# A change to a kernel

A Trainium2 kernel in raw Bass. Each change is traced through the code before it is run; then its result is given, and at the end why.

## The kernel

This version passes the check below. Parts that the changes do not touch are left out, as marked.

~~~python
from contextlib import ExitStack
import concourse.bass as bass
from concourse import mybir
F32 = mybir.dt.float32
F32R = mybir.dt.float32r
BF16 = mybir.dt.bfloat16
I32 = mybir.dt.int32
ALU = mybir.AluOpType
ACT = mybir.ActivationFunctionType
AX = mybir.AxisListType
P = 128
N = 10000
E = 5000
D = 512
H = 8
K = D // P
NT = -(-N // P)
NP = NT * P
ET = -(-E // P)
EP = ET * P
BE = 2 * P
NB = EP // BE
# ... lines 23 to 25 left out
NEG_SLOPE = 0.01
START = -1e30
WR_EDGE, W0, WR_SRC, WR_DST, WQ, WK, WV, WO = range(8)
# ... lines 29 to 34 stand in the diff
    if isinstance(count, int) and count <= 0:
        return
    eng.wait_ge(sem, count)
# ... lines 38 to 40 left out
def landed(j, s, k, ring):
    if isinstance(j, int):
        return 16 * ((j - k) // ring + 1)
    return (j - s) * (16 // ring) + 16 * ((s - k) // ring + 1)
def sweep(eng, n, lag, unroll, head, step, split=None, tail=True):
# ... lines 46 to 49 left out
    for first, last in zip(bounds, bounds[1:]):
        with eng.Fori(0, (last - first) // unroll) as i:
            for s in range(unroll):
                step(i * unroll + (first + s), s, lambda k, of=n, first=first: first < of)
# ... lines 54 to 61 left out
def gnn_kernel(nc, x, dst_in, src_in, eid_in, ea, weights, br, bv, rows, out):
    g = Shared()
    g.x, g.dst_in, g.src_in, g.eid_in, g.ea, g.weights = x, dst_in, src_in, eid_in, ea, weights
# ... lines 65 to 67 left out
    g.sdst = dram("sorted_dst", [EP + P, 1], I32)
    g.ssrc = dram("sorted_src", [EP + P, 1], I32)
    g.seid = dram("sorted_edge", [EP + P, 1], I32)
    g.dinv_table = dram("dinv_table", [NP, 1], F32)
    g.goes_row = dram("goes_row", [1, EP + 1], BF16)
    g.edge_part = dram("edge_part", [EP, D], F32)
    g.sum_table = dram("sum_table", [EP + P, D], F32)
    g.x1_table = dram("x1_table", [NP, D], F32)
    g.coef_table = dram("coef_table", [NB, H, 2 * BE], F32)
    g.msg_table = dram("msg_table", [EP + P, D], F32)
    with ExitStack() as whole:
        def sem(name, ctx=whole):
            return ctx.enter_context(nc.semaphore(name))
        def sb(ctx, name, shape, dt=F32):
            return ctx.enter_context(nc.sbuf_tensor(name, shape, dt))
        def banks(ctx, name, n=8):
# ... lines 84 to 88 left out
        g.node_in = [sem(f"node_rows_in{s}") for s in range(8)]
# ... lines 90 to 92 left out
            g.w_hi = sb(weights_only, "w_hi", [P, NW, K * D], F32R)
            g.w_lo = sb(weights_only, "w_lo", [P, NW, K * D], F32R)
# ... lines 95 to 126 left out
        g.over_lo = sb(whole, "rows_over_w_lo", [P, NW, K * D])
# ... lines 128 to 138 left out
        g.bk_row = sb(whole, "bk_row", [P, D])
        g.bv_col = sb(whole, "bv_col", [P, K])
        def w_half(to, i):
            return to[:].rearrange("p w n -> p (w n)")[:, bass.ds(i * WH, WH)]
        def load_half(eng, to, i):
            return eng.dma_start(to.rearrange("p (k n) -> p k n", k=K // 2),
                                 weights[bass.ds(i * (D // 2), D // 2), :].rearrange("(k p) n -> p k n", p=P))
        def w(half, slot, k, lo=0, n=D):
            return half[:, slot, k * D + lo:k * D + lo + n]
        def product(pe, to, left, right, first, last, onto=False):
            pe.matmul(to, left[0], right[1], start=first, stop=False, skip_group_check=onto)
            pe.matmul(to, left[1], right[0], start=False, stop=False, skip_group_check=onto)
            return pe.matmul(to, left[0], right[0], start=False, stop=last, skip_group_check=onto)
# ... lines 152 to 155 left out
        g.sb, g.sem, g.banks, g.w, g.product = sb, sem, banks, w, product
        g.w_half, g.load_half = w_half, load_half
        with ExitStack() as front:
            g.node_x = sb(front, "node_x", [P, 8, D])
            g.node_sum = sb(front, "node_sum", [P, 4, D])
# ... lines 161 to 200 left out
def prologue_stage(nc, g):
    sb, sem = g.sb, g.sem
    R = 4
    RP = 4
    PRE = 11
    LATE = 4
    with ExitStack() as ctx:
# ... lines 208 to 210 left out
        x_rows = g.node_sum
# ... lines 212 to 223 left out
        ps_x, ps_back, ps_r = ps[2:4], ps[4:6], ps[6:8]
# ... lines 225 to 241 left out
        r_mm, part_ok, part_out = sem("edge_part_in_psum"), sem("edge_part_ready"), [sem(f"edge_part_out{s}") for s in range(RP)]
        g.part_out, g.part_mm = part_out, r_mm
        g.bias_step = sem("bias_step")
        deg_step = sem("dst_degree_step")
        g.row_ok, g.part_ok = row_ok, part_ok
        RUNS, ENDS, CARRIED, CARRY_TURNED, COUNTED, TURNED, DEGREES, ROOTS, DINV_DST = 2, 4, 5, 6, 7, 8, 9, 10, 11
        w_in = g.w_in = [sem(f"weights_in{s}") for s in range(5)]
        w_hi_ok, w_lo_ok = g.w_hi_ok, g.w_lo_ok = sem("weights_high"), sem("weights_low")
        def by_k(row):
            return row.rearrange("p (k e) -> p k e", k=K)
# ... lines 252 to 265 stand in the diff
            g.load_half(sp, g.w_half(g.over_lo, i), i).then_inc(w_in[i // 2], 16)
        def store_part(t):
            sp.wait_ge(part_ok, t + 1)
            sp.dma_start(g.edge_part[t * P:(t + 1) * P, :], part[:, t % RP, :]).then_inc(part_out[t % RP], 16)
# ... lines 270 to 272 left out
        for i in range(2):
            sp.dma_start(ix.flat[:, i, :], g.dst_in[i:i + EP, :].rearrange("(t p) c -> t (p c)", p=P)).then_inc(checked_in, 16)
        for to, of in ((g.sdst, g.dst_in), (g.ssrc, g.src_in), (g.seid, g.eid_in)):
# ... lines 276 to 280 left out
        for i, (of, o) in enumerate(((g.sdst, 0), (g.ssrc, 0), (g.seid, 0), (g.sdst, 1))):
            sp.dma_start(ix.flat_s[:, i, :], of[o:o + EP, :].rearrange("(t p) c -> t (p c)", p=P)).then_inc(flat_in, 16)
# ... lines 283 to 285 left out
        sp.dma_start(g.bv_col[:], g.bv.rearrange("(k p) -> p k", p=P), allow_slow_non_contiguous=True).then_inc(const_in, 16)
        sp.dma_start(g.b_row[:], g.rows[0:1, :].to_broadcast([P, D])).then_inc(const_in, 16)
        sp.dma_start(g.bk_row[:], g.rows[2:3, :].to_broadcast([P, D])).then_inc(const_in, 16)
        sp.wait_ge(start_ok, 2)
        sp.dma_start(g.goes_row[0:1, 0:1], ix.same[0:1, P:P + 1]).then_inc(row_in, 16)
        sp.dma_start(g.goes_row[0:1, 1:EP + 1].rearrange("a (t p) -> (a t) p", p=P), ix.same[:, 0:P]).then_inc(row_in, 16)
# ... lines 292 to 295 left out
        sp.dma_start(g.goes_flat[:], g.goes_row[0:1, 0:EP].rearrange("a (t p) -> (a t) p", p=P)).then_inc(goes_in, 16)
        sp.dma_start(g.goes_on[:], g.goes_row[0:1, 0:EP].to_broadcast([P, EP])).then_inc(goes_in, 16)
# ... lines 298 to 304 left out
        sp.dma_start(g.sum_table[EP:EP + P, :], ix.zero[:]).then_inc(stored, 16)
        sp.dma_start(g.msg_table[EP:EP + P, :], ix.zero[:]).then_inc(stored, 16)
# ... lines 307 to 328 left out
        for j in range(NB + 1):
            one, two = first_and_second(j)
# ... lines 331 to 357 left out
    def scalar_program(act):
        def weights_high(i):
# ... lines 360 to 363 left out
            nc.scalar.copy(g.w_half(g.w_hi, i), g.w_half(g.over_lo, i)).then_inc(w_hi_ok, 1)
        def high(t):
            act.wait_ge(ea_in[t % R], 16 * (t // R + 1))
            wait(act, r_mm, t - R + 1)
            nc.scalar.copy(ea_hi[:, t % R, :, :], ea_cols[:, t % R, :, :]).then_inc(ea_hi_ok, 1)
        def part_rows(t):
            act.wait_ge(r_mm, t + 1)
            wait(act, part_out[t % RP], 16 * (t // RP))
            nc.scalar.copy(part[:, t % RP, :], ps_r[t % 2][:]).then_inc(part_ok, 1)
# ... lines 373 to 382 left out
        for i in range(2):
            g.load_half(act, g.w_half(g.over_lo, i), i).then_inc(w_in[(0, 4)[i]], 16)
            act.dma_start(ea_tile(i), g.ea[i * P:(i + 1) * P, :]).then_inc(ea_in[i], 16)
# ... lines 386 to 421 left out
        for j in range(NB + 1):
            one, two = first_and_second(j)
            next_one, next_two = first_and_second(j + 1)
            if j == NB:
                first, second, third, fourth = ahead(j)
# ... lines 427 to 451 left out
    def gpsimd_program(pool):
# ... lines 453 to 466 left out
        nc.gpsimd.iota(ix.none_at[:], [[0, NT]], base=EP, channel_multiplier=1, allow_small_or_imprecise_dtypes=True).then_inc(const_ok, 1)
# ... lines 468 to 470 left out
        with pool.If(flag > 0):
            pool.wait_ge(copied, 48)
            nc.gpsimd.dma_start(ix.dst_row[:], g.dst_in[0:EP, :].rearrange("e c -> (e c)").unsqueeze(0).to_broadcast([P, EP])).then_inc(count_in, 16)
            for i, of in enumerate((g.dst_in, g.src_in, g.eid_in)):
                nc.gpsimd.dma_start(ix.cols[:, i, :], of[0:EP, :].rearrange("(t p) c -> p (t c)", p=P), allow_slow_non_contiguous=True).then_inc(count_in, 16)
            nc.gpsimd.iota(ix.place_row[:], [[1, EP]], base=0, channel_multiplier=0, allow_small_or_imprecise_dtypes=True).then_inc(counted, 1)
# ... lines 477 to 501 left out
    def tensor_program(pe):
# ... lines 503 to 507 left out
        def edge_part(t):
            if t == 0:
                pe.wait_ge(w_lo_ok, 1)
            pe.wait_ge(ea_lo_ok, t + 1)
            wait(pe, part_ok, t - 1)
            for k in range(K):
                if t == 0 and k == 2:
                    turn_tables()
                    pe.wait_ge(w_lo_ok, 2)
                mm = g.product(pe, ps_r[t % 2][:], [h[:, t % R, k, :] for h in (ea_hi, ea_lo)],
                               [g.w(h, WR_EDGE, k) for h in (g.w_hi, g.w_lo)], k == 0, k == K - 1)
            mm.then_inc(r_mm, 1)
# ... lines 520 to 540 left out
        for t in range(ET):
            mm = pe.matmul(ps_back[0][:, 0:NT], ix.hot_low[:, t, :], ix.hot_high[:, t, :], start=t == 0, stop=t == ET - 1)
        mm.then_inc(index_step, 1)
# ... lines 544 to 560 left out
        for j in range(NB + 1):
            one, two = first_and_second(j)
            next_one, next_two = first_and_second(j + 1)
            if j == NB:
                first, second, third, fourth = ahead(j)
# ... lines 566 to 582 left out
    def vector_program(dve):
# ... lines 584 to 589 left out
        def weights_low(i):
            dve.wait_ge(w_hi_ok, i + 1)
            v.tensor_tensor(g.w_half(g.w_lo, i), g.w_half(g.over_lo, i), g.w_half(g.w_hi, i).bitcast(F32), ALU.subtract).then_inc(w_lo_ok, 1)
        def low(t):
            dve.wait_ge(ea_hi_ok, t + 1)
            v.tensor_tensor(ea_lo[:, t % R, :, :], ea_cols[:, t % R, :, :], ea_hi[:, t % R, :, :].bitcast(F32), ALU.subtract).then_inc(ea_lo_ok, 1)
# ... lines 596 to 682 left out
        then(v.tensor_tensor(b, a, ps_x[1][:, 0:NT], ALU.subtract))
        then(v.scalar_tensor_tensor(c, ps_x[0][:, 0:NT], -1.0, b, ALU.add, ALU.add))
        then(v.tensor_tensor(e, ix.none_at[:], c, ALU.subtract))
# ... lines 686 to 706 left out
        for j in range(NB + 1):
# ... lines 708 to 718 left out
            if j + 2 < EARLY:
                weights_low(j + 2)
    return sync_program, scalar_program, gpsimd_program, tensor_program, vector_program
def node_stage(nc, g):
    sb, sem = g.sb, g.sem
    with ExitStack() as ctx:
# ... lines 725 to 727 left out
        xr, rn = g.node_x, g.node_sum
# ... lines 729 to 731 left out
        z = sb(ctx, "node_z", [P, 2, D])
        y = sb(ctx, "node_y", [P, RY, D])
        x1 = sb(ctx, "node_x1", [P, RY, D])
# ... lines 735 to 740 stand in the diff
        FIRST_PIECE = 16
        AFTER_PIECES = FIRST_PIECE + (2 * NW - EARLY) * WH // PIECE
        def has_piece(j):
            return not isinstance(j, int) or FIRST_PIECE <= j < AFTER_PIECES
        def piece(half, j):
            return half[:].rearrange("p w n -> p (w n)")[:, bass.ds((j - FIRST_PIECE) * PIECE + EARLY * WH, PIECE)]
        b_in = g.const_in
        open_ok, seed_ok = sem("banks_written"), sem("node_bias_in_psum")
        g.open_ok = open_ok
        x_in, rn_in = g.node_in, g.sum_in
        agg_ok = sem("node_agg_ok")
# ... lines 752 to 757 stand in the diff
        def by_k(row):
            return row.rearrange("p (k e) -> p k e", k=K)
    def sync_program(sp):
        def load_later(i):
            g.load_half(sp, g.w_half(g.over_lo, i + EARLY), i + EARLY).then_inc(later_in, 16)
        def step(j, s, on):
            if isinstance(j, int) and j == 11:
                load_later(0)
            if s == 0 and not (isinstance(j, int) and (j < FIRST_PIECE or j + 8 >= AFTER_PIECES)):
                sp.wait_ge(later_in, (j - FIRST_PIECE) * 2 + 16)
                load_later((j - FIRST_PIECE) // 8 + 1)
            if on(0) and not (isinstance(j, int) and j < RX):
                wait(sp, y_ok, j - RX + 1)
                sp.dma_start(xr[:, s, :], g.x[bass.ds(j * P, P), :]).then_inc(x_in[s], 16)
            if on(10):
                q = (s - 10) % RY
                sp.wait_ge(x1_ok, j - 9)
# ... lines 775 to 780 stand in the diff
        for j in range(-2, NT + 6):
            i = j - 6
            if i >= 0:
                pool.wait_ge(leaky_ok, i + 1)
# ... lines 785 to 794 left out
    def scalar_program(act):
        def step(j, s, on):
            if on(6):
# ... lines 798 to 804 stand in the diff
            if on(4):
                h = s % 2
                act.wait_ge(turned, j - 3)
                wait(act, mm_ok, j - 5)
                nc.scalar.copy(g_hi[:, h, :, :], by_k(ps_t[h][:])).then_inc(hi_ok, 1)
            if has_piece(j):
                if s == 0:
                    act.wait_ge(later_in, (j - FIRST_PIECE) * 2 + 16)
                nc.scalar.copy(piece(g.w_hi, j), piece(g.over_lo, j)).then_inc(g.w_hi_ok, 1)
# ... lines 814 to 817 left out
            if on(3):
                if isinstance(j, int) and j == 3:
                    act.wait_ge(b_in, 64)
                    act.wait_ge(open_ok, 4)
                wait(act, leaky_ok, j - 6)
                nc.scalar.copy(ps_o[(s - 3) % 4][:], g.b_row[:]).then_inc(seed_ok, 1)
# ... lines 824 to 827 left out
                nc.scalar.activation(x1[:, q, :], y[:, q, :], ACT.Identity, bias=mv[:, q, 3:4], scale=mv[:, q, 2:3]).then_inc(x1_ok, 1)
        sweep(act, NT, 10, 8, 16, step)
# ... lines 830 to 842 stand in the diff
            if on(4):
                h = s % 2
                dve.wait_ge(hi_ok, j - 3)
                v.tensor_tensor(g_lo[:, h, :, :], by_k(ps_t[h][:]), g_hi[:, h, :, :].bitcast(F32), ALU.subtract).then_inc(lo_ok, 1)
            if on(6):
                h = s % 2
                dve.wait_ge(z_ok, j - 5)
                v.scalar_tensor_tensor(z[:, h, :], ps_o[(s - 6) % 4][:], NEG_SLOPE, z[:, h, :], ALU.mult, ALU.max).then_inc(leaky_ok, 1)
# ... lines 851 to 871 left out
            if has_piece(j):
                dve.wait_ge(g.w_hi_ok, j - FIRST_PIECE + EARLY + 1)
                v.tensor_tensor(piece(g.w_lo, j), piece(g.over_lo, j), piece(g.w_hi, j).bitcast(F32), ALU.subtract).then_inc(g.w_lo_ok, 1)
        sweep(dve, NT, 9, 8, 16, step)
# ... lines 876 to 882 stand in the diff
            if on(5):
                q = (s - 5) % 2
                to = ps_o[(s - 5) % 4][:]
                pe.wait_ge(lo_ok, j - 4)
                pe.wait_ge(seed_ok, j - 4)
                for k in range(K):
                    mm = g.product(pe, to, [h[:, q, k, :] for h in (g_hi, g_lo)],
                                   [g.w(h, W0, k) for h in (g.w_hi, g.w_lo)], False, k == K - 1, onto=True)
                mm.then_inc(mm_ok, 1)
            if on(3):
# ... lines 893 to 898 left out
                if isinstance(j, int) and j == 3:
# ... lines 900 to 902 left out
def edge_stage(nc, g):
    sb, sem = g.sb, g.sem
    SN = 4
    with ExitStack() as ctx:
# ... lines 907 to 910 left out
        vt = sb(ctx, "v_turned", [P, 2, K, BE])
        both = sb(ctx, "dst_rows_and_msg", [P, 2, D])
        k_rows = sb(ctx, "k_rows", [P, 2, D])
        expo = sb(ctx, "expo", [H, 2, BE])
        total = sb(ctx, "total", [H, 2, BE + 1])
        coef = sb(ctx, "coef_all", [P, K, 2, BE])
# ... lines 917 to 920 left out
        goes_b = sb(ctx, "goes_b", [H, 2, BE], BF16)
        start_b = sb(ctx, "start_b", [H, BE])
        top = sb(ctx, "top", [H, 2, BE + 1])
        node = sb(ctx, "node_rows", [P, SN, D])
        bq_row = sb(ctx, "bq_row", [P, D])
# ... lines 926 to 931 stand in the diff
        xt = [h[:, W0, :].rearrange("p (o k e) -> p o k e", o=2, k=K) for h in (g.w_hi, g.w_lo)]
        rt = [h[:, WR_EDGE, 0:K * BE].rearrange("p (k e) -> p k e", k=K) for h in (g.w_hi, g.w_lo)]
        st = [h[:, WR_EDGE, K * BE:].rearrange("p (k e) -> p k e", k=K) for h in (g.w_hi, g.w_lo)]
        def two(banks):
            return [b[:].rearrange("p (m e) -> p m e", m=2) for b in banks]
        const_in, init_ok = g.const_in, sem("edge_init")
        idx_ok, again_idx = sem("edge_idx_ok"), sem("again_idx_ok")
        rows_in = [sem(f"rows_in{s}") for s in range(2)]
        again_in = [sem(f"again_in{s}") for s in range(2)]
# ... lines 941 to 947 stand in the diff
        v_mm, v_ok = sem("v_product"), sem("v_ok")
        qk_ok, score_ok, a_t = sem("qk_multiplied"), sem("score_ok"), sem("score_turned")
# ... lines 950 to 959 left out
        node_in = sem("node_in")
# ... lines 961 to 966 left out
        wide = ps_t + ps_r
# ... lines 968 to 970 left out
        late_o = [ps_o, ps_qk, ps_o]
        def nodes_up_to(b):
            return min(SN * (b + 1), NT) if isinstance(b, int) else SN * (b + 1)
        def n_nodes(i):
# ... lines 975 to 980 stand in the diff
                    sp.wait_ge(u_ok, 2 * (j - 4) + q + 1)
                    sp.dma_start(g.msg_table[bass.ds((j - 4) * BE + q * P, P), :], both[:, q, :]).then_inc(u_out[q], 16)
            if on(0):
                if isinstance(j, int) and j == 0:
# ... lines 985 to 987 left out
                sp.dma_start(goes_b[:, s, :], g.goes_row[0:1, bass.ds(j * BE, BE)].to_broadcast([H, BE])).then_inc(goes_in[s], 16)
            if on(2):
# ... lines 990 to 994 left out
                for half in range(2):
                    of = c.rearrange("(k two) n -> two k n", two=2)[half:half + 1, :, :]
                    sp.dma_start(coef[half * 64:(half + 1) * 64, :, :, :].rearrange("p k c e -> p k (c e)"),
# ... lines 998 to 1003 stand in the diff
                        continue
                    sp.dma_start(node[:, q, :], g.x1_table[bass.ds(i * P, P), :]).then_inc(node_in, 16)
        sweep(sp, NB, 4, 2, 6, step, tail=False)
        def store_u(b):
            for q in range(2):
                sp.wait_ge(u_ok, 2 * b + q + 1)
                sp.dma_start(g.msg_table[b * BE + q * P:b * BE + (q + 1) * P, :], late_u[max(b - Z + 2, 0)][:, q, :]).then_inc(u_out[q], 16)
# ... lines 1011 to 1019 left out
        for half in range(2):
            of = c.rearrange("(k two) n -> two k n", two=2)[half:half + 1, :, :]
            sp.dma_start(coef[half * 64:(half + 1) * 64, :, :, :].rearrange("p k c e -> p k (c e)"), of.to_broadcast([64, K, 2 * BE])).then_inc(coef_in, 16)
# ... lines 1023 to 1033 left out
    def gpsimd_program(pool):
        def gather(j, s, q):
            t = 2 * j + q
            first = isinstance(j, int) and j < 2
            if not (isinstance(j, int) and j == 0):
                if q == 0 and not first:
                    pool.wait_ge(part_in[(s - 1) % 2], 2 * landed(j, s, 1, 2))
                pool.wait_ge(turned, 4 * (j - 1) + 3 + q)
            if not first:
                nc.gpsimd.tensor_copy(idx[:, q, :], g.edge_idx[:, bass.ds(t, 1), 0:3].rearrange("p t c -> p (t c)")).then_inc(idx_ok, 1)
                wait_alone(pool, idx_ok, t - 3, g.passed)
            for o in range(2):
                at = g.edge_idx[:, t, 1 + o:2 + o] if first else idx[:, q, 1 + o:2 + o]
                nc.gpsimd.indirect_dma_start(out=rows[:, q, o, :], out_offset=None, in_=g.x1_table,
# ... lines 1048 to 1053 stand in the diff
            nc.gpsimd.indirect_dma_start(out=part[:, s, q, :], out_offset=None, in_=g.edge_part,
                                         in_offset=bass.IndirectOffsetOnAxis(ap=at, axis=0)).then_inc(part_in[s], 16)
        for r, out in enumerate(g.x1_out):
# ... lines 1057 to 1066 left out
        def step(j, s, on):
            if on(0):
                if not (isinstance(j, int) and j == 0):
# ... lines 1070 to 1095 left out
        sweep(pool, NB, 4, 2, 6, step, tail=False)
# ... lines 1097 to 1102 left out
        def take_node_squares(b, dst_squares):
            for i in range(SN * b, nodes_up_to(b)):
# ... lines 1105 to 1108 left out
                nc.gpsimd.tensor_tensor(g.sum_xx[n, :], g.sum_xx[n, :], node[n, i - SN * b, :], ALU.subtract).then_inc(sq_added, 1)
# ... lines 1110 to 1139 left out
    def scalar_program(act):
        def high(j, o):
            if not (isinstance(j, int) and j == 0):
                act.wait_ge(r_mm, 2 * j) if o == 0 else act.wait_ge(q_mm, 2 * j)
            for q in range(2):
                act.wait_ge(turned, 4 * j + 2 * o + q + 1)
                nc.scalar.copy(xt[0][:, o, :, q * P:(q + 1) * P], ps_t[q][:].rearrange("p (k e) -> p k e", k=K)).then_inc(x_hi, 1)
        def r_high(b):
# ... lines 1148 to 1153 stand in the diff
                    t = 2 * (j - 4) + q
                    act.wait_ge(m_added, t + 1)
                    nc.scalar.activation(ps_o[q][:], both[:, q, :], ACT.Square).then_inc(uu_ok, 1)
                    nc.scalar.activation(again[:, q, :], again[:, q, :], ACT.Square).then_inc(xx_ok, 1)
            if on(3):
                act.wait_ge(scan_ok, K * (j - 3) + K)
                wait(act, o_mm, 2 * (j - 3))
                nc.scalar.copy(st[0], vt[:, (s - 3) % 2, :, :]).then_inc(s_hi, 1)
# ... lines 1162 to 1165 left out
            if on(2):
                act.wait_ge(gap_ok, j - 1)
                nc.scalar.activation(expo[:], expo[:], ACT.Exp, scale=float(D // H) ** -0.5).then_inc(exp_ok, 1)
                for q in range(SN):
                    i = (j - 2) * SN + q
                    act.wait_ge(x_added, i + 1)
                    r = slice(0, n_nodes(i))
# ... lines 1173 to 1178 stand in the diff
                    act.wait_ge(bias_step, BIASES)
                wait(act, s_lo, j - 2)
                for m in range(K):
                    nc.scalar.activation(vt[:, (s - 1) % 2, m, :], two(ps_r)[m // 2][:, m % 2, :], ACT.Identity, bias=g.bv_col[:, m:m + 1]).then_inc(v_ok, 1)
        sweep(act, NB, 4, 2, 6, step, tail=False)
# ... lines 1184 to 1196 left out
        def sum_high(b):
            act.wait_ge(scan_ok, K * b + K)
            act.wait_ge(o_mm, 2 * b)
            nc.scalar.copy(st[0], vt[:, b % 2, :, :]).then_inc(s_hi, 1)
        squares(Z - 3, both, again, ps_o)
# ... lines 1202 to 1208 left out
        for m in range(K):
            nc.scalar.activation(vt[:, Z % 2, m, :], two(ps_r)[m // 2][:, m % 2, :], ACT.Identity, bias=g.bv_col[:, m:m + 1]).then_inc(v_ok, 1)
# ... lines 1211 to 1213 left out
        for m in range(K):
            act.wait_ge(scan_ok, K * Z + m + 1)
            nc.scalar.copy(rt[0][:, m, :], vt[:, Z % 2, m, :]).then_inc(s_hi, 1)
        squares(Z - 1, late_u[1], late[1], late_o[1])
        squares(Z, late_u[2], late[2], late_o[2])
    def vector_program(dve):
        v = nc.vector
        def low(j, o):
            for q in range(2):
                dve.wait_ge(x_hi, 4 * j + 2 * o + q + 1)
                v.tensor_tensor(xt[1][:, o, :, q * P:(q + 1) * P], ps_t[q][:].rearrange("p (k e) -> p k e", k=K),
                                xt[0][:, o, :, q * P:(q + 1) * P].bitcast(F32), ALU.subtract).then_inc(x_lo, 1)
        def maxima(b, s):
# ... lines 1227 to 1229 left out
            v.tensor_scalar(st0, goes_b[:, s, :], 1.0, -START, ALU.subtract, ALU.mult).then_inc(mine, 1)
# ... lines 1231 to 1234 left out
            v.tensor_copy(top[:, 1 - s, 0:1], m[:, BE:BE + 1])
            v.tensor_tensor(expo[:, 0, :], m[:, 0:BE], st0, ALU.add).then_inc(mine, 1)
            dve.wait_ge(mine, MINE * b + 3)
            v.tensor_tensor(expo[:, 0, :], expo[:, 0, :], m[:, 1:], ALU.subtract)
            v.tensor_tensor(expo[:, 1, :], scores(b), m[:, 1:], ALU.subtract).then_inc(gap_ok, 1)
        def coefficients(b, s):
# ... lines 1241 to 1244 left out
            v.tensor_copy(total[:, 1 - s, 0:1], z[:, BE:BE + 1])
            v.tensor_tensor(expo[:, 0, :], expo[:, 0, :], z[:, 0:BE], ALU.mult)
            v.reciprocal(start_b[:], z[:, 1:]).then_inc(mine, 1)
            dve.wait_ge(mine, MINE * b + 5)
            v.tensor_tensor(expo[:], expo[:], start_b[:].unsqueeze(1).to_broadcast([H, 2, BE]), ALU.mult).then_inc(cp_ok, 1)
# ... lines 1250 to 1256 left out
        def keep_carry(b, s):
            dve.wait_ge(scan_ok, K * b + K)
            v.tensor_copy(carry[:], vt[:, s, :, BE - 1]).then_inc(mul_ok, 1)
# ... lines 1260 to 1264 left out
        def sum_low(b, s):
            dve.wait_ge(s_hi, b + 1)
            v.tensor_tensor(st[1], vt[:, s, :, :], st[0].bitcast(F32), ALU.subtract).then_inc(s_lo, 1)
        def add_q(b, q):
            dve.wait_ge(q_mm, 2 * b + q + 1)
            wait(dve, qk_ok, 2 * (b - 1) + q + 1)
            v.tensor_tensor(q_rows[:, q, :], ps_qk[q][:], bq_row[:], ALU.add).then_inc(q_ok, 1)
        def add_k(b, q):
            dve.wait_ge(k_mm, 2 * b + q + 1)
            v.tensor_tensor(k_rows[:, q, :], ps_qk[q][:], bk_row[:], ALU.add).then_inc(k_ok, 1)
# ... lines 1275 to 1278 left out
        def add_part(b, s):
            for q in range(2):
# ... lines 1281 to 1283 left out
                v.tensor_tensor(part[:, s, q, :], ps_r[q][:], part[:, s, q, :], ALU.add).then_inc(r_sum, 1)
        def r_low(b):
            for q in range(2):
                e = slice(q * P, (q + 1) * P)
# ... lines 1288 to 1299 stand in the diff
                    add_k(j - 2, q)
            if on(4):
                for q in range(2):
# ... lines 1303 to 1308 left out
                    v.scalar_tensor_tensor(both[:, q, :], ps_o[q][:], last, again[:, q, :], ALU.mult, ALU.add).then_inc(u_ok, 1)
                    wait(dve, m_added, t)
                    v.scalar_tensor_tensor(g.sum_y[:], ps_o[q][:], last, g.sum_y[:], ALU.mult, ALU.add).then_inc(m_added, 1)
# ... lines 1312 to 1314 left out
            if on(4):
                dve.wait_ge(sq_added, nodes_up_to(j - 3))
                for q in range(2):
# ... lines 1318 to 1320 left out
                    v.tensor_tensor(g.acc_xx[:], g.acc_xx[:], ps_o[q][:], ALU.add).then_inc(uu_added, 1)
# ... lines 1322 to 1333 left out
                coefficients(j - 2, s)
            if on(1):
                for q in range(2):
# ... lines 1337 to 1342 stand in the diff
                    dve.wait_ge(sq_ok, i + 1)
                    wait(dve, sq_added, i)
                    if q == 0:
# ... lines 1346 to 1348 left out
        sweep(dve, NB, 4, 2, 6, step, tail=False)
# ... lines 1350 to 1373 left out
        for q in range(2):
            add_rows(Z - 3, q, ps_o, again, again_in, 16 * (Z - 2), both)
            add_messages(Z - 3, q, ps_o)
# ... lines 1377 to 1379 left out
        for q in range(2):
            add_sum_squares(Z - 3, q, ps_o)
# ... lines 1382 to 1412 left out
        def last_low(m):
            dve.wait_ge(s_hi, Z + m + 1)
            v.tensor_tensor(rt[1][:, m, :], vt[:, Z % 2, m, :], rt[0][:, m, :].bitcast(F32), ALU.subtract).then_inc(s_lo, 1)
        dve.wait_ge(v_ok, K * NB)
        dve.wait_ge(mul_ok, 2 * Z)
        for m in range(K):
            to = vt[:, Z % 2, m, :]
            dve.wait_ge(coef_wide, m + 1)
            v.tensor_tensor(to, to, wide[m][:, BE:], ALU.mult).then_inc(mul_ok, 1)
            dve.wait_ge(mul_ok, 2 * Z + m + 1)
            v.tensor_tensor_scan(to, wide[m][:, 0:BE], to, carry[:, m:m + 1], ALU.mult, ALU.add).then_inc(scan_ok, 1)
# ... lines 1424 to 1435 left out
    def tensor_program(pe):
# ... lines 1437 to 1444 left out
        def by_columns(slots, parts, ms):
            n = len(slots) * K
            for m in ms:
                for i in range(n):
                    slot, k = slots[i // K], i % K
                    mm = g.product(pe, two(ps_r)[m // 2][:, m % 2, :], [g.w(h, slot, k, m * P, P) for h in (g.w_hi, g.w_lo)],
                                   parts(i // K, k), i == 0, i == n - 1)
            return mm
        def by_rows(to, left, slot):
            for k in range(K):
                mm = g.product(pe, to, left(k), [g.w(h, slot, k) for h in (g.w_hi, g.w_lo)], k == 0, k == K - 1)
            return mm
        def sources(b, q):
            for i in range(2 * K):
                o, k = i // K, i % K
                mm = g.product(pe, ps_r[q][:], [h[:, o, k, q * P:(q + 1) * P] for h in xt],
                               [g.w(h, (WR_SRC, WR_DST)[o], k) for h in (g.w_hi, g.w_lo)], i == 0, i == 2 * K - 1)
            mm.then_inc(r_mm, 1)
        def turn_r(b, s):
            for q in range(2):
                pe.wait_ge(r_sum, 2 * b + q + 1)
                for k in range(K):
                    tr = pe.transpose(ps_r[q][:, k * P:(k + 1) * P], part[:, s, q, k * P:(k + 1) * P], g.ident[:])
                tr.then_inc(r_turned, 1)
        def turn_scores(b):
            pe.wait_ge(score_ok, 2 * b + 2)
            if not (isinstance(b, int) and b == Z):
# ... lines 1472 to 1475 left out
        def messages(b, q):
# ... lines 1477 to 1481 left out
            by_rows(ps_o[q][:], lambda k: [h[:, k, q * P:(q + 1) * P] for h in st], WO).then_inc(o_mm, 1)
        def keys(b, q):
            pe.wait_ge(q_ok, 2 * b + q + 1)
            by_rows(ps_qk[q][:], lambda k: [h[:, k, q * P:(q + 1) * P] for h in rt], WK).then_inc(k_mm, 1)
        def queries(b, q):
            wait(pe, k_ok, 2 * (b - 1) + q + 1)
# ... lines 1488 to 1506 stand in the diff
            if on(2):
# ... lines 1508 to 1517 stand in the diff
            if on(3):
# ... lines 1519 to 1524 stand in the diff
                for q in range(2):
                    keys(j - 1, q)
        sweep(pe, NB, 3, 2, 6, step, tail=False)
# ... lines 1528 to 1538 left out
        by_columns([WV], left_r, range(0, 2))
        turn_scores(Z)
        by_columns([WV], left_r, range(2, K)).then_inc(v_mm, 1)
# ... lines 1542 to 1551 left out
        for q in range(2):
            by_rows(late_o[1][q][:], lambda k: [h[:, k, q * P:(q + 1) * P] for h in st], WO).then_inc(o_mm, 1)
        pe.wait_ge(uu_added, 2 * (Z - 1))
        for k in range(K):
            pe.wait_ge(s_lo, Z + k + 1)
            for q in range(2):
                mm = g.product(pe, late_o[2][q][:], [h[:, k, q * P:(q + 1) * P] for h in rt], [g.w(h, WO, k) for h in (g.w_hi, g.w_lo)], k == 0, k == K - 1)
                if k == K - 1:
                    mm.then_inc(o_mm, 1)
    return sync_program, scalar_program, gpsimd_program, tensor_program, vector_program
def finish_stage(nc, g):
    sb, sem = g.sb, g.sem
    R = 8
# ... lines 1565 to 1569 left out
    LATE = 4
# ... lines 1571 to 1654 left out
    def gpsimd_program(pool):
# ... lines 1656 to 1659 left out
        for k in range(NT + LATE):
            if k < NT:
                pool.wait_ge(u_ok, k + 1)
                nc.gpsimd.indirect_dma_start(out=u(k), out_offset=None, in_=g.msg_table,
                                             in_offset=bass.IndirectOffsetOnAxis(ap=g.last_edge[:, k:k + 1], axis=0),
                                             bounds_check=EP - 1, oob_is_err=False).then_inc(u_in[k % R], 16)
# ... lines 1666 to 1670 left out
    def tensor_program(pe):
        def write_whole(to):
            pe.matmul(to[:], g.w(g.w_hi, WO, 0, 0, P), g.w(g.w_hi, WO, 0), start=True, stop=True).then_inc(open_ok, 1)
        pe.wait_ge(g.coef_scanned, K * NB)
        for i, acc in enumerate((g.sum_y, g.acc_xx)):
            pe.wait_ge(sums_ok, i + 1)
            for k in range(K):
                mm = pe.matmul(ps[0][:, i * K + k:i * K + k + 1], acc[:, k * P:(k + 1) * P], g.ones[:, 0:1], start=True, stop=True)
        mm.then_inc(tot_ok, 1)
# ... lines 1680 to 1706 left out
    def scalar_program(act):
        def copy(j):
            i = j // 4
            act.wait_ge(x_in[i % HOMES], x_before[i % HOMES] + 16 * (i // HOMES + 1))
            wait(act, sum_ok, j - R + 1)
            nc.scalar.copy(u(j), x1(j)).then_inc(u_ok, 1)
# ... lines 1713 to 1725 left out
        nc.scalar.copy(scale_row[:], scale[:]).then_inc(wide_ok, 1)
# ... lines 1727 to 1740 left out
    def vector_program(dve):
# ... lines 1742 to 1749 left out
        v.tensor_tensor(g.acc_xx[:], g.acc_xx[:], g.sum_xx[:], ALU.subtract).then_inc(sums_ok, 1)
# ... lines 1751 to 1755 left out
        then(v.scalar_tensor_tensor(var[:], ps[0][:, K:2 * K], 1.0 / N, var[:], ALU.mult, ALU.subtract))
        v.tensor_scalar(var[:], var[:], 0.0, None, ALU.max).then_inc(var_ok, 1)
        then(v.tensor_tensor(mean[:], mean[:], consts[:, 0, :], ALU.add))
        then(v.tensor_tensor(mean[:], consts[:, 0, :], mean[:], ALU.subtract))
# ... lines 1760 to 1764 left out
        v.tensor_tensor(lo[:, 0, :], factor[:, 0, :], hi[:, 0, :].bitcast(F32), ALU.subtract).then_inc(split_ok, 1)
# ... lines 1766 to 1771 left out
        v.tensor_tensor(lo[:, 1, :], factor[:, 1, :], hi[:, 1, :].bitcast(F32), ALU.subtract).then_inc(split_ok, 1)
# ... lines 1773 to 1806 left out
def kernel(**inputs):
# ... lines 1808 to 1810 left out
    a = {k: np.asarray(v) for k, v in inputs.items()}
    def padded(rows, n, fill=0):
        to = np.full((n,) + rows.shape[1:], fill, rows.dtype)
# ... lines 1814 to 1827 stand in the diff
    }
    arrays = {f"in_{k}": np.ascontiguousarray(v) for k, v in arrays.items()}
    nc = bacc.Bacc("TRN2", target_bir_lowering=False, num_devices=1)
# ... lines 1831 to 1835 left out
~~~

## The check

Each version is built for the chip and then run in the instruction-level simulator with its race detector on. The run must end, and the outputs must be finite and agree with the reference within bounds. A version can fail by a data race, a semaphore race, a deadlock, NaN or inf, wrong values, a read of memory that it has not written, or a refusal by the build. The simulator fills memory that was never written with NaN and refuses most reads of bytes that still belong to an earlier tile.

## Change 1, to the kernel above

~~~diff
--- before.py
+++ after.py
@@ -29,6 +29,8 @@
 NW = 8
 WH = K * D // 2
 EARLY = 8
+POST = 4
+SPLIT = EARLY + (2 * NW - EARLY) * 8
 PIECE = 128
 HOMES = 12
 def wait(eng, sem, count):
@@ -252,14 +254,14 @@
         def ea_tile(s):
             return g.node_x[:, R + s, :]
         def ahead(j):
-            n = ET - PRE - LATE
-            return range(PRE + j * n // NB, PRE + (j + 1) * n // NB) if j < NB else range(ET - LATE, ET)
+            n = ET - PRE - LATE - POST
+            return range(PRE + j * n // NB, PRE + (j + 1) * n // NB) if j < NB else range(ET - LATE - POST, ET - POST)
         def first_and_second(j):
             tiles = list(ahead(j)) if j <= NB else []
             return tiles[0:1], tiles[1:2]
     def sync_program(sp):
         def load_ea(t):
-            if t < ET:
+            if t < ET - POST:
                 wait(sp, ea_lo_ok, t - R + 1)
                 sp.dma_start(ea_tile(t % R), g.ea[t * P:(t + 1) * P, :]).then_inc(ea_in[t % R], 16)
         def load_weights(i):
@@ -735,6 +737,7 @@
         stats = sb(ctx, "node_stats", [P, RY, 6])
         mv = sb(ctx, "node_mv", [P, RY, 4])
         root = sb(ctx, "node_root", [P, RY, 1])
+        g.br_wide = [sb(ctx, "edge_bias_hi", [P, K, P], F32R), sb(ctx, "edge_bias_lo", [P, K, P], F32R)]
         ps = g.ps
         ps_t, ps_o = ps[0:2], ps[4:8]
         later_in = g.later_in = sem("later_weights_in")
@@ -752,6 +755,7 @@
         turned, hi_ok, lo_ok, mm_ok = (sem(n) for n in ("node_turned", "node_high", "node_low", "node_product"))
         z_ok, leaky_ok, y_ok, stat_ok, root_ok, scale_ok, x1_ok = (sem(n) for n in (
             "node_z_ok", "node_leaky", "node_y_ok", "node_stat", "node_root_ok", "node_scale", "x1_ok"))
+        g.leaky_ok = leaky_ok
         x1_out = g.x1_out = [sem(f"x1_out{s}") for s in range(RY)]
         def by_k(row):
             return row.rearrange("p (k e) -> p k e", k=K)
@@ -775,6 +779,9 @@
                 sp.dma_start(g.x1_table[bass.ds((j - 10) * P, P), :], x1[:, q, :]).then_inc(x1_out[q], 16)
         sweep(sp, NT, 10, 8, 16, step)
         sp.wait_ge(b_in, 64)
+        for t in range(ET - POST, ET):
+            sp.wait_ge(g.part_ok, t + 1)
+            sp.dma_start(g.edge_part[t * P:(t + 1) * P, :], g.node_sum[:, t - (ET - POST), :]).then_inc(g.part_out[t % len(g.part_out)], 16)
         for s in range(RY):
             sp.wait_ge(x1_out[s], 16 * ((NT - 1 - s) // RY + 1))
     def gpsimd_program(pool):
@@ -798,7 +805,7 @@
                 q = (s - 6) % 2
                 if isinstance(j, int) and j == 6:
                     for out in g.part_out:
-                        act.wait_ge(out, 16 * ET // len(g.part_out))
+                        act.wait_ge(out, 16 * (ET - POST) // len(g.part_out))
                 act.wait_ge(mm_ok, j - 5)
                 wait(act, y_ok, j - 7)
                 nc.scalar.copy(z[:, q, :], ps_o[(s - 6) % 4][:]).then_inc(z_ok, 1)
@@ -830,13 +837,12 @@
     def vector_program(dve):
         v = nc.vector
         def split_edge_bias():
-            dve.wait_ge(g.part_mm, ET)
             dve.wait_ge(b_in, 64)
             br_wide = g.br_col[:].unsqueeze(2).to_broadcast([P, K, P])
-            to_hi, to_lo = (by_k(h[:, WR_EDGE, 0:K * BE])[:, :, 0:P] for h in (g.w_hi, g.w_lo))
-            v.tensor_copy(to_hi, br_wide).then_inc(g.bias_step, 1)
+            to_hi, to_lo = g.br_wide
+            v.tensor_copy(to_hi[:], br_wide).then_inc(g.bias_step, 1)
             dve.wait_ge(g.bias_step, 1)
-            v.tensor_tensor(to_lo, br_wide, to_hi.bitcast(F32), ALU.subtract).then_inc(g.bias_step, 1)
+            v.tensor_tensor(to_lo[:], br_wide, to_hi[:].bitcast(F32), ALU.subtract).then_inc(g.bias_step, 1)
         def step(j, s, on):
             if isinstance(j, int) and j == 7:
                 split_edge_bias()
@@ -876,7 +882,7 @@
     def tensor_program(pe):
         def open_banks():
             pe.wait_ge(g.row_ok, ET)
-            pe.wait_ge(g.part_ok, ET)
+            pe.wait_ge(g.part_ok, ET - POST)
             for bank in ps_o:
                 pe.matmul(bank[:], g.w(g.w_hi, W0, 0, 0, P), g.w(g.w_hi, W0, 0), start=True, stop=True).then_inc(open_ok, 1)
         def step(j, s, on):
@@ -926,6 +932,7 @@
         bk_row = g.bk_row
         ps = g.ps
         ps_r, ps_qk, ps_t, ps_o = ps[0:2], ps[2:4], ps[4:6], ps[6:8]
+        post_banks = ps_qk + ps_r
         def scores(b):
             bank = ps_t[1] if isinstance(b, int) and b == NB - 1 else ps_o[1]
             return bank[0:H, 0:BE]
@@ -941,7 +948,7 @@
         part_in = g.part_in
         goes_in = [sem(f"starts_in{s}") for s in range(2)]
         r_turned, bias_step = sem("r_turned"), g.bias_step
-        BIAS_SPLIT, BIAS_KEYS, BIAS_VALUES, BIASES = 2, 3, 4, 7
+        BIAS_SPLIT, BIAS_KEYS, BIAS_VALUES, BIASES = 2, 3, 5, 7
         turned, x_hi, x_lo = sem("x_turned"), sem("x_high"), sem("x_low")
         r_mm, r_sum, r_hi, r_lo = sem("r_product"), sem("r_summed"), sem("r_high"), sem("r_low")
         q_mm, q_ok, k_mm, k_ok = sem("q_product"), sem("q_rows_ok"), sem("k_product"), sem("k_rows_ok")
@@ -975,6 +982,9 @@
             return LAST if isinstance(i, int) and i == NT - 1 else P
     def sync_program(sp):
         sp.dma_start(bq_row[:], g.rows[1:2, :].to_broadcast([P, D])).then_inc(const_in, 16)
+        sp.wait_ge(g.part_mm, ET)
+        for i in range(2):
+            g.load_half(sp, g.w_half(g.over_lo, 2 * WO + i), 2 * NW + i).then_inc(g.later_in, 16)
         def step(j, s, on):
             if on(4):
                 for q in range(2):
@@ -998,6 +1008,8 @@
                                  of.to_broadcast([64, K, 2 * BE])).then_inc(coef_in, 16)
             if on(1):
                 wait(sp, sq_added, SN * (j - 1))
+                if isinstance(j, int) and j == 1:
+                    sp.wait_ge(bias_step, BIAS_VALUES)
                 for q in range(SN):
                     i = (j - 1) * SN + q
                     if isinstance(i, int) and i >= NT:
@@ -1048,6 +1060,9 @@
                                              in_offset=bass.IndirectOffsetOnAxis(ap=at, axis=0)).then_inc(rows_in[q], 16)
         def gather_part(j, s, q):
             first = isinstance(j, int) and j < 2
+            if q == 0 and isinstance(j, int) and j == 0:
+                for out in g.part_out:
+                    pool.wait_ge(out, 16 * ET // len(g.part_out))
             if q == 0 and not first:
                 wait_alone(pool, r_turned, 2 * (j - 1), g.passed)
             at = g.edge_idx[:, 2 * j + q, 0:1] if first else idx[:, q, 0:1]
@@ -1148,6 +1163,9 @@
             for q in range(2):
                 act.wait_ge(r_turned, 2 * b + q + 1)
                 nc.scalar.copy(rt[0][:, :, q * P:(q + 1) * P], ps_r[q][:].rearrange("p (k e) -> p k e", k=K)).then_inc(r_hi, 1)
+        for i in range(POST):
+            act.wait_ge(g.part_mm, ET - POST + i + 1)
+            nc.scalar.copy(g.node_sum[:, i, :], post_banks[i][:]).then_inc(g.part_ok, 1)
         def step(j, s, on):
             if on(4):
                 for q in range(2):
@@ -1173,6 +1191,10 @@
                     nc.scalar.activation(node[r, q, :], node[r, q, :], ACT.Square).then_inc(sq_ok, 1)
             if on(0):
                 high(j, 1)
+            if isinstance(j, int) and j == 0:
+                for i in range(2):
+                    act.wait_ge(g.later_in, 16 * (2 * NW - EARLY) + 32)
+                    nc.scalar.copy(g.w_half(g.w_hi, 2 * WO + i), g.w_half(g.over_lo, 2 * WO + i)).then_inc(g.w_hi_ok, 1)
             if on(1):
                 act.wait_ge(v_mm, j)
                 if isinstance(j, int) and j == 1:
@@ -1288,12 +1310,16 @@
                 dve.wait_ge(r_hi, 2 * b + q + 1)
                 v.tensor_tensor(rt[1][:, :, e], ps_r[q][:].rearrange("p (k e) -> p k e", k=K), rt[0][:, :, e].bitcast(F32), ALU.subtract).then_inc(r_lo, 1)
         dve.wait_ge(const_in, 80)
-        dve.wait_ge(bias_step, BIAS_VALUES)
-        v.tensor_tensor(bk_row[:], ps_qk[0][:], bk_row[:], ALU.add).then_inc(bias_step, 1)
-        for h in range(2):
-            v.tensor_tensor(g.bv_col[:, 2 * h:2 * h + 2], two(ps_r)[h][:, :, 0], g.bv_col[:, 2 * h:2 * h + 2], ALU.add).then_inc(bias_step, 1)
-        dve.wait_ge(bias_step, BIASES)
         dve.wait_ge(init_ok, 3)
+        def add_biases():
+            dve.wait_ge(bias_step, BIAS_VALUES)
+            v.tensor_tensor(bk_row[:], ps_o[1][:], bk_row[:], ALU.add).then_inc(bias_step, 1)
+            v.tensor_tensor(g.bv_col[:], ps_o[0][:].rearrange("p (m e) -> p m e", m=K)[:, :, 0], g.bv_col[:], ALU.add).then_inc(bias_step, 1)
+            dve.wait_ge(bias_step, BIASES)
+        def output_weights_low():
+            for i in range(2):
+                dve.wait_ge(g.w_hi_ok, SPLIT + i + 1)
+                v.tensor_tensor(g.w_half(g.w_lo, 2 * WO + i), g.w_half(g.over_lo, 2 * WO + i), g.w_half(g.w_hi, 2 * WO + i).bitcast(F32), ALU.subtract).then_inc(g.w_lo_ok, 1)
         def step(j, s, on):
             if on(2):
                 for q in range(2):
@@ -1337,6 +1363,9 @@
                     add_q(j - 1, q)
             if on(0):
                 low(j, 1)
+            if isinstance(j, int) and j == 0:
+                add_biases()
+                output_weights_low()
             if on(2):
                 for q in range(SN):
                     i = (j - 2) * SN + q
@@ -1488,19 +1517,28 @@
             by_rows(ps_qk[q][:], lambda k: [h[:, 1, k, q * P:(q + 1) * P] for h in xt], WQ).then_inc(q_mm, 1)
         def left_r(o, k):
             return [h[:, k, :] for h in rt]
+        def late_edge_part(i):
+            for k in range(K):
+                mm = g.product(pe, post_banks[i][:], [g.w(h, WO, i, k * P, P) for h in (g.w_hi, g.w_lo)],
+                               [g.w(h, WR_EDGE, k) for h in (g.w_hi, g.w_lo)], k == 0, k == K - 1)
+            mm.then_inc(g.part_mm, 1)
+        def value_bias(first):
+            for m in (first, first + 1):
+                for k in range(K):
+                    mm = g.product(pe, ps_o[0][:, m * P:(m + 1) * P], [g.w(h, WV, k, m * P, P) for h in (g.w_hi, g.w_lo)],
+                                   [h[:, k, :] for h in g.br_wide], k == 0, k == K - 1)
+            mm.then_inc(bias_step, 1)
+        pe.wait_ge(g.w_lo_ok, SPLIT)
+        for i in range(POST):
+            late_edge_part(i)
+        pe.wait_ge(bias_step, BIAS_SPLIT)
+        pe.wait_ge(g.leaky_ok, NT)
+        by_rows(ps_o[1][:], lambda k: [h[:, k, :] for h in g.br_wide], WK).then_inc(bias_step, 1)
         def step(j, s, on):
-            if isinstance(j, int) and j == 0:
-                pe.wait_ge(bias_step, BIAS_SPLIT)
-                by_rows(ps_qk[0][:], lambda k: [h[:, k, 0:P] for h in rt], WK).then_inc(bias_step, 1)
-                for m in range(K):
-                    for k in range(K):
-                        mm = g.product(pe, two(ps_r)[m // 2][:, m % 2, 0:P], [g.w(h, WV, k, m * P, P) for h in (g.w_hi, g.w_lo)],
-                                       [h[:, k, 0:P] for h in rt], k == 0, k == K - 1)
-                mm.then_inc(bias_step, 1)
             if on(1):
                 pe.wait_ge(x_lo, 4 * j)
                 if isinstance(j, int) and j == 1:
-                    pe.wait_ge(bias_step, BIASES)
+                    pe.wait_ge(g.part_ok, ET)
                 wait(pe, v_ok, K * (j - 1))
                 for q in range(2):
                     sources(j - 1, q)
@@ -1508,10 +1546,14 @@
                 turn_scores(j - 2)
             if on(0):
                 turn(j, 0)
+            if isinstance(j, int) and j == 0:
+                value_bias(0)
             if on(1):
                 for q in range(2):
                     queries(j - 1, q)
             if on(3):
+                if isinstance(j, int) and j == 3:
+                    pe.wait_ge(g.w_lo_ok, SPLIT + 2)
                 messages(j - 3, 0)
             if on(1):
                 turn_r(j - 1, (s - 1) % 2)
@@ -1519,6 +1561,8 @@
                 messages(j - 3, 1)
             if on(0):
                 turn(j, 1)
+            if isinstance(j, int) and j == 0:
+                value_bias(2)
             if on(1):
                 pe.wait_ge(r_lo, 2 * j)
                 by_columns([WV], left_r, range(K)).then_inc(v_mm, 1)
@@ -1814,14 +1858,15 @@
         to[:rows.shape[0]] = rows
         return to
     wr = a["L1_gnn_Wr"].T
+    ea = padded(a["edge_attr_512"], EP).reshape(ET, P, K, P).transpose(0, 3, 2, 1).reshape(EP, D)
     arrays = {
         "x": padded(a["x"], NP),
         "dst_in": padded(a["dst"].reshape(E, 1), EP + P, N),
         "src_in": padded(a["src"].reshape(E, 1), EP + P),
         "eid_in": np.arange(EP + P, dtype=np.int32).reshape(EP + P, 1),
-        "ea": padded(a["edge_attr_512"], EP).reshape(ET, P, K, P).transpose(0, 3, 2, 1).reshape(EP, D),
+        "ea": ea[:(ET - POST) * P],
         "weights": np.concatenate([wr[2 * D:], a["L0_gnn_W"], wr[:D], wr[D:2 * D], a["L1_gnn_Wq"].T,
-                                   a["L1_gnn_Wk"].T, a["L1_gnn_Wv"].T, a["L1_gnn_Wo"].T]),
+                                   a["L1_gnn_Wk"].T, a["L1_gnn_Wv"].T, ea[(ET - POST) * P:], a["L1_gnn_Wo"].T]),
         "br": a["L1_gnn_br"],
         "bv": a["L1_gnn_bv"],
         "rows": np.stack([a[n] for n in ("L0_gnn_b", "L1_gnn_bq", "L1_gnn_bk", "L1_gnn_bo", "L1_gnn_gamma", "L1_gnn_beta")]),
~~~

### Trace

1. Hunks in order.
- Constants: POST = 4, SPLIT = 8 + 8*8 = 72.
- Prologue: `ahead` and `load_ea` stop at tile 36.
- Node stage: new SBUF pair `g.br_wide` (2 x 2 KiB); `g.leaky_ok` exported; SP stores tiles 36..39 from `g.node_sum` on `part_out`; ACT's `part_out` count is reduced; `split_edge_bias` loses its `part_mm` wait; `open_banks` waits for 36.
- Edge stage: `post_banks`; BIAS_VALUES = 5; two reloads of slot WO on `later_in`; an SP wait before `node`; a Pool wait before `part`; ACT copies from four banks and two weight halves; DVE `add_biases` and `output_weights_low`; PE late parts, bias products in ps_o, and altered waits.
- Host: `ea` is cut to 36 tiles; `weights` gains 512 rows.

2. Prologue counts. ET = 40 and NB = 20, so n = 40-11-4-4 = 21. j=0 gives range(11,12), j=10 gives range(21,22), j=19 gives range(30,32), and j=20 gives range(32,36). No j below NB has more than two tiles, and `first, second, third, fourth = ahead(j)` still gets four. `r_mm` and `part_ok` end the prologue at 36, and each `part_out` at 9*16 = 144. ACT's new count is 16*36//4 = 144, and `open_banks` waits for 36. These agree.

3. Does slot WO hold the right late data? Weight rows 7*512..8*512 are `ea[36*128:]`. Half 14 covers k=0,1 and half 15 covers k=2,3, so `w(h, WO, i)` holds tile 36+i. Columns k*P..k*P+P of the transposed layout are feature chunk k against edges, which is the left operand `g.w(h, WO, i, k * P, P)`. The right operand is WR_EDGE chunk k, as in `edge_part`. Reload halves 16 and 17 read rows 4096..4607, the true Wo. The values are right.

4. Are both parts of slot WO ready? Pieces run over j = 16..79, 64 of them, so `w_hi_ok` and `w_lo_ok` reach 8+64 = 72. PE waits `g.w_lo_ok, SPLIT` = 72 before `late_edge_part(0)`. Closed.

5. PSUM for the late parts. `post_banks` is banks 2, 3, 0, 1. The node stage used 0 and 1 as `ps_t`, read by ACT into `g_hi` and by DVE into `g_lo`. PE's last node product waits `lo_ok` for node 78, and DVE's last low part waits `hi_ok`, so both reads are over. The printed node code names only `ps[0:2]` and `ps[4:8]`, so banks 2 and 3 are idle. Four separate banks serve four tiles, so no reuse occurs among them. PE's next writer of banks 0 and 1 is `sources` at j=1, behind `pe.wait_ge(g.part_ok, ET)`, and `queries` into 2 and 3 follows it. ACT's copies have completed by then. No collision arises.

6. Is `g.node_sum` free when ACT writes it? ACT reaches the edge program after its node sweep, whose last step makes x1 of node 78 from the whole chain that starts with the sum rows. SP stores each slot after `part_ok` 37..40. `part_out` rises to 160 each, and Pool waits 16*40//4 = 160 before the first `gather_part`. No DRAM race on `edge_part` follows.

7. Can an edge buffer lie on `node_sum` and be written before SP's DMA reads it? `node_sum` belongs to `front`, and its closing place is in lines 161 to 200, left out; so are edge allocations 907 to 910. `part` would be covered by the `part_out` wait, while `rows` is gathered at j=0 without that wait. If `rows` precedes `part` in the region, it falls on the 16 KiB `node_x`. The layout cannot be fixed from the printed lines; the suspicion stays as a residual risk, with no printed fault.

8. `g.br_wide` at DVE node step 7: it may lie on prologue buffers, and the `part_mm` wait has gone. At j=6 DVE waits `z_ok` 1, and ACT increments that only after all `part_out` reach 144. Those stores follow all 36 products and copies. So j=7 still comes after the prologue's edge tiles, and the removed wait is covered. PE row work is covered by `row_ok` in `open_banks`. On the other side, SP waits `bias_step` 5 before writing `node`, after PE's last read of `br_wide`. Whether another edge buffer touches those bytes is again not printed.

9. `bias_step`: DVE gives 1 and 2, the key product 3, `value_bias(0)` 4, `value_bias(2)` 5, then DVE's two adds 6 and 7. BIASES is 7, and ACT still waits for it before using `bv_col`. DVE's former three adds are now two, which matches one more PE increment.

10. Banks 6 and 7 for the biases. PE waits `leaky_ok` 79, the last DVE read of the node output banks, itself after ACT's `z_ok`. The key product goes whole to bank 7. `value_bias` puts four 128-column groups in bank 6, each with its own start. The Trainium skill (PSUM) says a start clears the written-bits of the whole bank but not the data, and each group finishes its k loop before the next opens, so finished sums stay. DVE reads `[:, :, 0]`, four values per partition, matching `bv_col` [P, 4], with one PSUM input per instruction. The next writer of bank 7 is the scores, which need `add_k`, after `add_biases` on the same engine; messages write banks 6 and 7 from j=3. Ordered.

11. Reload of Wo. SP waits `part_mm` 40, so PE has finished reading both WO halves, then loads two halves. `later_in` was 8*16 = 128 and becomes 160; ACT waits exactly 16*8+32 = 160 before either copy, so partial increments of two DMAs cannot satisfy it. Could the new increments meet the old wait for 128? They follow `part_mm`, which follows `w_lo_ok` 72, which follows that wait. ACT raises `w_hi_ok` to 73 and 74, DVE waits SPLIT+i+1 and raises `w_lo_ok` to 74, and PE waits SPLIT+2 at j=3 before the first `messages`. The pe head of 6 keeps j=3 an integer. The slots rt, st (WR_EDGE) and xt (W0) are not WO, and their first overwrites follow PE turns issued after the late parts and keyed to them. Sound.

12. Is there a cycle? SP, at the node end, waits for ACT's copies; ACT waits for PE; PE waits for `w_lo_ok` 72 from the node sweep. None needs an edge action of SP. Pool's `part_out` wait needs only SP. PE at j=0 runs turn, bias, turn, bias; DVE does `low(0,1)` before waiting for 5; ACT does `high(0,1)` before waiting for `later_in`, which SP has issued before its sweep. The key product needs only `leaky_ok` and `bias_step` 2, both from the node sweep. Each chain ends.

13. Build matters: `br_wide` is F32R written by DVE, as the former targets were, with a 128-column right operand. It adds 4 KiB to the node context, whose total cannot be formed. The input DRAM tensors are declared in left-out lines.

14. Every printed count and order agrees. The riskiest new access is ACT's write and SP's read of `g.node_sum` beside edge buffers; Pool's `pool.wait_ge(out, 16 * ET // len(g.part_out))` closes it for `part`, though the overlay is not fully shown. Next is `br_wide`, closed by SP's `bias_step` wait for `node`. A pass is forecast, with an overlay race as the main alternative.

Verdict before the run: it passes the check (chance of passing: 77 in 100).

### Result

The version passed the check. It also gave the right result on a Trainium2 chip.

## Why change 1 passed

A near version failed with a data race:

~~~text
RaceCondition: Single-core race (core 0)
WRITE(node_rows) without proper synchronization with prior op READ(edge_bias_hi) which is PE instruction #2142, but this WRITE is only synchronized with PE instructions through #2119. The current op is SDMA packets on HWDGE queue of SP (qSPDynamicHW) engines 0,1,2,3,4,5,6,7,8,9,10,11,12,13,14,15 (#311 on engine 0).
Prior Instruction I-6797 :  PE Matmult out=[dt.float32@ps6_set:[[512, 128], [1, 128]]] in=[dt.float32r@edge_bias_hi_set:[[512, 128], [1, 128]], dt.float32r@w_hi_set+12288:[[16384, 128], [1, 128]]] start_tensor_calc=False stop_tensor_calc=False tile_size=(128, 128) tile_position=(0, 0) 
[cut]
~~~

From that version to this one:

~~~diff
--- before.py
+++ after.py
@@ -1009,4 +1009,6 @@
             if on(1):
                 wait(sp, sq_added, SN * (j - 1))
+                if isinstance(j, int) and j == 1:
+                    sp.wait_ge(bias_step, BIAS_VALUES)
                 for q in range(SN):
                     i = (j - 1) * SN + q
~~~

The place most easily broken is the memory of `g.br_wide`. The node stage allocates it, and the edge stage's `node` reuses its bytes. The message shows this: a WRITE of `node_rows` by SP's DMA against a PE READ of `edge_bias_hi`, in a matmul whose output is ps6 and whose weights are `w_hi_set+12288`. That is 6 * 2048, slot WV, so the reader is `value_bias` writing `ps_o[0]`.

At j=1 SP's only wait beside that load is `wait(sp, sq_added, SN * (j - 1))`. Its count is 0, so `wait` returns at once. SP's earlier `sp.wait_ge(g.part_mm, ET)` covers only the late edge parts, which PE issues before the bias products. This fits the message: synchronised through #2119, read at #2142.

The added `sp.wait_ge(bias_step, BIAS_VALUES)` waits for 5: two DVE increments, the key product, and one from each `value_bias` call. The fifth sits on the last matmul that reads `g.br_wide`, and the Trainium skill (TensorE) says matmuls complete in program order. Later `node` loads follow on the same SP queue.

Rule, from the message and the code: a DMA into reused bytes must wait for their last reader on a compute engine.

The trace in hindsight. The forecast was right. Step 8 decided it, with "SP waits `bias_step` 5 before writing `node`, after PE's last read"; step 9 recounts the 5. Step 14 put `g.node_sum` first and this access second, while the near version's run failed on this one. Steps 7, 8 and 13 left buffer placement or a space total open because those lines are left out. Step 7's placing of `rows` on `node_x` was a guess. The message settles that `node_rows` overlaps `edge_bias_hi`. The pass reports no race or space refusal in this build; the chip's right result shows no harm there, though not the exact layout.

To carry over. When operands move into a buffer whose bytes a later stage reuses, find the first write to those bytes and check that its wait count is above zero and covers the last read of the moved operand.
